# Cross-attention followed by a routed mixture-of-experts feed-forward network, tile by tile

A Trainium2 kernel in raw Bass, and a series of changes to it. Each change is traced through the code, then its result is given.

The kernel handles eight tiles of 512 tokens: normalisation, attention over a short context, residual, second normalisation, top-expert routing and a feed-forward of 16 chunks. Each engine has its own instruction stream and goes through the same order of `step(T, c, odd)` calls in `walk`; one call serves the feed-forward of tile `T`, the attention output and routing of `main = T + 1`, and the projections and scores of `early = T + 2`. The `PROLOGUE` list brings tiles 0 and 1 up to that state. PE multiplies fp32 values as high and low parts into PSUM banks, ACT copies the high part out, DVE subtracts to get the low part, Pool does element products, and SP issues DMAs. Only counted semaphores order the engines, so every reuse of a bank or slot by another engine rests on a wait.

## The inputs

The reference program's inputs, by name, type and shape:

~~~text
x: float32 [16, 256, 128]
ctx_768: float32 [16, 64, 96]
L0_xattn_Wq: float32 [128, 512]
L0_xattn_Wk: float32 [96, 512]
L0_xattn_Wv: float32 [96, 512]
L0_xattn_Wout: float32 [512, 128]
L0_xattn_bout: float32 [128]
L0_ffn_W_router: float32 [128, 8]
L0_ffn_W_gate: float32 [8, 128, 256]
L0_ffn_b_gate: float32 [8, 256]
L0_ffn_W_up: float32 [8, 128, 256]
L0_ffn_b_up: float32 [8, 256]
L0_ffn_W_out: float32 [8, 256, 128]
L0_ffn_b_out: float32 [8, 128]
~~~

## The kernel

This version passes the check below. Parts that the changes do not touch are left out, as marked.

~~~python
from contextlib import ExitStack
import concourse.bass as bass
from concourse import mybir
F32 = mybir.dt.float32
F32R = mybir.dt.float32r
U32 = mybir.dt.uint32
ALU = mybir.AluOpType
ACT = mybir.ActivationFunctionType
AX_X = mybir.AxisListType.X
P = 128
EPS = 1e-5
NORM_EPS = 1e-8
def xattn_moe_kernel(nc, x, ctx_in, Wq, Wk, Wv, Wout, bout, Wr, Wg, bg, Wu, bu, Wo, bo, out):
    NB, SEQ, D = x.shape
    _, J, CD = ctx_in.shape
    INNER = Wq.shape[1]
    DH = 64
    H = INNER // DH
    HP = H // 2
    E, _, M = Wg.shape
    MC = M // P
    TOK = 512
    KT = TOK // P
    BT = TOK // SEQ
    NT = NB * SEQ // TOK
    CH = E * MC
    HB = H // 2
    SCALE = DH ** -0.5
    LAG = 3
    WB_PARTS = ((0, 1), (1, 4), (4, 8))
    NHB = 4
    PAIR = 2 * BT * J
# ... lines 33 to 35 left out
    ctxT_dram = [nc.dram_tensor(f"ctxT_{n}_scratch", (CD, (NT + 1) * BT * J), F32, kind="Internal").ap() for n in ("hi", "lo")]
    w_dram = nc.dram_tensor("expert_weights_scratch", (E, TOK), F32, kind="Internal").ap()
    with ExitStack() as stack:
        def sb(name, shape, dt=F32):
            return stack.enter_context(nc.sbuf_tensor(name, shape, dt))
        def sem(name):
            return stack.enter_context(nc.semaphore(name))
# ... lines 43 to 121 left out
        def gate_sb(c):
            return ffn_tmp[:, c % 2, :]
        def gw_sb(c):
            return ffn_tmp[:, 2 + c % 2, :]
        def h_sb(c):
            return ffn_tmp[:, 4 + c % 2, :]
        def bank(name):
            return stack.enter_context(nc.psum_tensor(name, [P, 512], F32))
# ... lines 130 to 148 left out
        S = {n: sem(n) for n in names}
        def wait(eng, name, value):
            if not isinstance(value, int) or value > 0:
                eng.wait_ge(S[name], value)
        def live(t):
            return t is not None and (not isinstance(t, int) or 0 <= t < NT)
        def first(t):
            return isinstance(t, int) and t == 0
        def prologue(t):
            return isinstance(t, int) and t < 2
        def ahead(t):
            return t if isinstance(t, int) else t % NT
        def walk(eng, step):
            for half, c in PROLOGUE:
                if half == 0:
                    step(-2, c, 0)
                elif half == 1:
                    step(-1, c, 1, early_on=False)
                else:
                    step(-1, c, 1, main_on=False)
            for c in range(5):
                step(0, c, 0)
            with eng.Fori(0, NT // 2 - 1) as pair:
                T = pair * 2
                for c in range(5, CH):
                    step(T, c, 0)
                for c in range(CH):
                    step(T + 1, c, 1)
                for c in range(5):
                    step(T + 2, c, 0)
            for c in range(5, CH):
                step(NT - 2, c, 0)
            for c in range(CH):
                step(NT - 1, c, 1)
            for c in range(5):
                step(NT, c, 0)
        PROLOGUE = ((0, 8), (0, 9), (2, 3), (0, 10), (0, 11), (0, 12), (0, 13), (0, 14), (0, 15), (1, 0), (1, 1), (2, 4), (1, 2), (1, 3), (1, 4), (2, 7), (1, 5), (1, 6), (2, 8), (1, 7), (2, 9), (1, 8), (2, 10), (1, 9), (1, 10), (1, 11), (2, 11), (1, 12), (2, 12), (1, 13), (2, 13), (1, 14), (2, 14), (1, 15), (2, 15))
        def as_f32(ap):
            return ap.bitcast(F32)
        def folded(n):
            return (S_ps, O_ps, gate_ps[0], gate_ps[1])[n][0:CD, :].rearrange("p (q d) -> p q d", d=D)
        def a_bank(tile, q):
            return ((O_ps, S_ps, up_ps[0], up_ps[1]) if prologue(tile) else (O_ps, S_ps) * 2)[q]
        def xT_bank(tile):
            return up_ps[1] if prologue(tile) and not first(tile) else T_ps
        def s_bank(tile, k):
            return up_ps[0] if prologue(tile) and k % 2 else S_ps
        def b_bank(tile, q):
            return gate_ps[q] if prologue(tile) else O_ps
        def pT_bank(tile, k):
            return T_ps if k % 2 == 0 else y_ps if first(tile) else O_ps
        def ot_bank(tile, b):
            return up_ps[0] if first(tile) and b == 1 else O_ps
        block = stack.enter_context(nc.Block())
        @block.sync
        def _(sp):
# ... lines 205 to 224 left out
                         Wu.rearrange("e p m -> p e m")).then_inc(S["ffn_w_loaded"], 16)
            sp.dma_start(ffn_tmp[:, 0:4, :].rearrange("p a n -> p (a n)").rearrange("p (c d) -> p c d", d=D),
                         Wo.rearrange("e (m p) d -> p (e m) d", p=P)).then_inc(S["ffn_w_loaded"], 16)
            sp.wait_ge(S["bo_lo_ready"], 1)
            sp.dma_start(as_f32(bo_hhl[0:2 * E, :]), as_f32(bo_hi[0:2 * E, :])).then_inc(S["bo_ready"], 16)
            sp.dma_start(as_f32(bo_hhl[2 * E:3 * E, :]), as_f32(bo_lo[2 * E:3 * E, :])).then_inc(S["bo_ready"], 16)
            sp.wait_ge(S["prep_ctx_lo"], 2)
            sp.dma_start(ctxT_dram[0][:, 0:NB * J], as_f32(ctxT_hi)).then_inc(S["ctxT_saved"], 16)
            sp.dma_start(ctxT_dram[1][:, 0:NB * J], as_f32(ctxT_lo)).then_inc(S["ctxT_saved"], 16)
            sp.wait_ge(S["ctxT_saved"], 32)
            def step(T, c, odd, main_on=True, early_on=True):
                y_of, main, early = T - 1, T + 1 if main_on else None, T + 2 if early_on else None
                def index(t):
                    return t if isinstance(t, int) else sp.snap(t)
                if c == 4 and live(y_of):
                    at = index(y_of)
                    sp.wait_ge(S["y_added"], y_of + 1)
                    sp.dma_start(out_t[at], y_out[:, :, :]).then_inc(S["y_stored"], 16)
                if c == 7 and live(main) and live(T + 3):
                    at = index(ahead(T + 3))
                    sp.wait_ge(S["x1_ready"], main * 2 + 2)
                    sp.dma_start(x_raw[:, 1 - odd, :, :], x_t[at]).then_inc(S["x_loaded"], 16)
                if c in (8, 10) and live(early):
                    q = (c - 8) // 2
                    sp.wait_ge(S["b_lo_done"], early * 2 + q + 1)
                    wait(sp, "ot_ready", early * 2)
                    for b in range(BT):
                        for par in range(2):
                            for src, dst in ((bs_hi, b_hi), (bs_lo, b_lo)):
                                sp.dma_start(
                                    as_f32(dst[par * J:(par + 1) * J, b, 2 * q:2 * q + 2, :]),
                                    as_f32(src[b * J:(b + 1) * J, 4 * q:4 * q + 4, :]).rearrange(
                                        "p (n r) d -> p n r d", r=2)[:, :, par, :]).then_inc(S["b_moved"], 16)
                if c == 11 and live(early) and live(T + 3) and odd:
                    at = index(ahead(T + 3) * (BT * J))
                    sp.wait_ge(S["b_ready"], early * 2 + 2)
                    cols = slice(at, at + PAIR) if isinstance(T, int) else bass.ds(at, PAIR)
                    sp.dma_start(as_f32(ctxc_hi[:, :]), ctxT_dram[0][:, cols]).then_inc(S["ctxc_loaded"], 16)
                    sp.dma_start(as_f32(ctxc_lo[:, :]), ctxT_dram[1][:, cols]).then_inc(S["ctxc_loaded"], 16)
                if c == 14 and live(main):
                    sp.wait_ge(S["wT_done"], main * 2 + 1)
                    sp.dma_start(w_dram, wT[3 * E:4 * E, :]).then_inc(S["w_saved"], 16)
                    sp.wait_ge(S["w_saved"], main * 16 + 16)
                    if isinstance(main, int) and main == 0:
                        sp.wait_ge(S["w_lo_ready"], 2)
                    for n, (e0, e1) in enumerate(WB_PARTS):
                        if e1 == E:
                            wait(sp, "gw_done", T * CH + CH)
                        sp.dma_start(wb[:, e0:e1, :], w_dram[e0:e1, :].partition_broadcast(P)
                                     ).then_inc(S[f"wb_loaded{n}"], 16)
# ... lines 275 to 279 left out
        def _(pe):
            def mm3(o, w_h, w_l, m_h, m_l, start=True, stop=True):
                nc.tensor.matmul(o, w_h, m_h, start=start, stop=False)
                nc.tensor.matmul(o, w_h, m_l, start=False, stop=False)
                return nc.tensor.matmul(o, w_l, m_h, start=False, stop=stop)
# ... lines 285 to 319 left out
            def a_piece(early, q, ps):
                for i in range(2):
                    h = 2 * q + i
                    last = mm3(ps[:, i * PAIR:(i + 1) * PAIR], m_hi[:, h, :], m_lo[:, h, :], ctxc_hi[:, :], ctxc_lo[:, :])
                last.then_inc(S["a_ready"], 1)
            def xn_T(early):
                pe.wait_ge(S["xn_ready"], early + 1)
                for k in range(KT):
                    last = nc.tensor.transpose(xT_bank(early)[:, k * P:(k + 1) * P], xn[:, k, :], ident[:, :])
                last.then_inc(S["xT_ready"], 1)
# ... lines 330 to 351 left out
            def b_piece(early, odd_tile, q):
                w = slice(odd_tile * P, odd_tile * P + P)
                mm3(b_bank(early, q)[:, :], ctxc_hi[:, w], ctxc_lo[:, w],
                    n_hi[:, 4 * q:4 * q + 4, :].rearrange("p h d -> p (h d)"),
                    n_lo[:, 4 * q:4 * q + 4, :].rearrange("p h d -> p (h d)")).then_inc(S["b_ready"], 1)
            def scores(early, odd_tile, k):
                b = odd_tile * BT + k // 2
                w = slice(k * P, k * P + P)
                mm3(s_bank(early, k)[:, :], xnT_hi[:, w], xnT_lo[:, w], a_hi[:, b, :, :].rearrange("p h j -> p (h j)"),
                    a_lo[:, b, :, :].rearrange("p h j -> p (h j)")).then_inc(S["s_ready"], 1)
            def probs_T(a, k):
                pe.wait_ge(S["norm_done"], a * KT + k + 1)
                for q in range(HP):
                    last = nc.tensor.transpose(pT_bank(a, k)[:, q * P:(q + 1) * P],
                                               probs[:, k, 2 * q:2 * q + 2, :].rearrange("p h j -> p (h j)"),
                                               ident[:, :])
                last.then_inc(S["pT_ready"], 1)
            def attn_out(a, b):
                w = slice(b * SEQ, (b + 1) * SEQ)
                for q in range(HP):
                    last = mm3(ot_bank(a, b)[:, w], b_hi[:, b, q, :], b_lo[:, b, q, :], pT_hi[:, q, w], pT_lo[:, q, w],
                               start=(q == 0), stop=(q == HP - 1))
                last.then_inc(S["ot_ready"], 1)
            def step(T, c, odd, main_on=True, early_on=True):
                y_of, main, early = T - 1, T + 1 if main_on else None, T + 2 if early_on else None
                if live(T):
# ... lines 378 to 381 left out
                    if c == 0 and isinstance(T, int) and T == 0:
                        pe.wait_ge(S["w_lo_ready"], 3)
                        pe.wait_ge(S["w_hi_ready"], 3)
                    wait(pe, "gate_done", n - 1)
                    mm3(gate_ps[c % 2][:, :], wg_hi[:, c, :], wg_lo[:, c, :], rhs_h, rhs_l).then_inc(S["gate_ready"], 1)
                    wait(pe, "h_done", n - 1)
                    mm3(up_ps[c % 2][:, :], wu_hi[:, c, :], wu_lo[:, c, :], rhs_h, rhs_l).then_inc(S["up_ready"], 1)
                t, d = (T, c - LAG) if c >= LAG else (T - 1, c - LAG + CH)
                if live(t):
                    if d == 0:
                        wait(pe, "y_read", t)
                        pe.wait_ge(S["wT_done"], t * 2 + 2)
                        if isinstance(t, int) and t == 0:
                            pe.wait_ge(S["bo_ready"], 32)
                            pe.wait_ge(S["prep_ctx_lo"], 2)
                        nc.tensor.matmul(y_ps[:, :], bo_hhl[:, :], wT_r[0:3 * E, :], start=True, stop=False)
                    pe.wait_ge(S["h_lo_done"], t * CH + d + 1)
                    mm3(y_ps[:, :], wo_hi[:, d, :], wo_lo[:, d, :], h_hi[:, d % NHB, :], h_lo[:, d % NHB, :],
                        start=False, stop=(d == CH - 1)).then_inc(S["down_done"], 1)
                if live(early):
                    if c in (5, 6) and not odd:
                        if c == 5:
                            pe.wait_ge(S["ctxc_loaded"], early * 16)
                            pe.wait_ge(S["ot_read"], early * 2)
                            pe.wait_ge(S["s_sub"], early * KT)
                        else:
                            pe.wait_ge(S["a_lo_done"], early * 2 + 2)
                        for q in (2 * (c - 5), 2 * (c - 5) + 1):
                            a_piece(early, q, a_bank(early, q))
                    if c == 7:
                        if not prologue(early):
                            pe.wait_ge(S["x1_ready"], early * 2)
                        xn_T(early)
                    if 8 <= c < 8 + KT:
                        k = c - 8
                        if k == 0:
                            pe.wait_ge(S["xT_lo"], early + 1)
                            pe.wait_ge(S["a_lo_done"], early * 2 + 4 if not odd else early * 2 + 2)
                        elif not prologue(early):
                            pe.wait_ge(S["s_sub"], early * KT + k)
                        elif k > 1:
                            pe.wait_ge(S["s_sub"], early * KT + k - 1)
                        scores(early, odd, k)
                    if c in (8, 10):
                        q = (c - 8) // 2
                        if prologue(early):
                            pe.wait_ge(S["prep_fold_lo"], 4)
                            wait(pe, "b_lo_done", early * 2)
                        elif q == 0:
                            wait(pe, "ot_read", early * 2)
                        else:
                            pe.wait_ge(S["b_lo_done"], early * 2 + 1)
                        b_piece(early, odd, q)
                if live(main):
                    if c == 0:
                        wait(pe, "wT_done", main * 2)
                        probs_T(main, 1)
                        pe.wait_ge(S["pT_lo_done"], main * KT + 1)
# ... lines 440 to 443 left out
                if live(main):
                    if c == 2:
                        pe.wait_ge(S["b_moved"], main * 256 + 256)
                        pe.wait_ge(S["pT_lo_done"], main * KT + (2 if first(main) else 4))
                        attn_out(main, 0)
                    if c == 4:
# ... lines 450 to 460 left out
                if live(main):
# ... lines 462 to 493 left out
                    if c == 14:
                        pe.wait_ge(S["w_ready"], main + 1)
                        for k in range(KT):
                            last = nc.tensor.transpose(O_ps[0:4 * E, k * P:(k + 1) * P], wst[:, k, :], ident[:, :])
                        last.then_inc(S["wT_ready"], 1)
                if c == 15 and live(early):
                    if first(early):
# ... lines 501 to 505 left out
        def _(act):
            copy = nc.scalar.copy
            act.wait_ge(S["prep_T"], 1)
            copy(y_out[:, :, :].rearrange("p k d -> p (k d)"), gate_ps[0][:, :]).then_inc(S["wqT_read"], 1)
            def fold_hi(n):
                act.wait_ge(S["prep_fold"], n + 1)
                dst = (m_hi, m_hi, n_hi, n_hi)[n][:, :, :].rearrange("p (q r) d -> p r q d", r=2)[:, n % 2, :, :]
                nc.scalar.mul(dst, folded(n), SCALE if n < 2 else 1.0).then_inc(S["prep_fold_hi"], 1)
            def xn_apply(early, odd):
                act.wait_ge(S["ln1_rstd"], early + 1)
                act.wait_ge(S["x_loaded"], early * 16 + 16)
                for k in range(KT):
                    last = nc.scalar.activation(xn[:, k, :], x_raw[:, odd, k, :], ACT.Identity,
                                                bias=nmr[:, k:k + 1], scale=rstd[:, k:k + 1])
                last.then_inc(S["xn_ready"], 1)
            def a_hi_part(early, q):
                act.wait_ge(S["a_ready"], early * 2 + q + 1)
                copy(a_hi[:, :, 2 * q:2 * q + 2, :].rearrange("p b h j -> p h b j"),
                     a_bank(early, q)[:, :].rearrange("p (h b j) -> p h b j", h=2, j=J)).then_inc(S["a_hi_done"], 1)
            def xT_hi_part(early):
                act.wait_ge(S["xT_ready"], early + 1)
                copy(xnT_hi[:, :], xT_bank(early)[:, :]).then_inc(S["xT_hi"], 1)
            fold_hi(0)
            fold_hi(1)
            act.wait_ge(S["prep_ctx_T"], 1)
            copy(ctxc_hi[:, :], up_ps[1][0:CD, 0:PAIR])
            copy(ctxT_hi[:, 0:512], up_ps[1][0:CD, :]).then_inc(S["prep_ctx_hi"], 1)
            xn_apply(0, 0)
            act.wait_ge(S["prep_T"], 3)
            copy(yT_sb[:, 0:HP * CD], up_ps[0][:, 0:HP * CD]).then_inc(S["wvT_read"], 1)
            for q in range(4):
                a_hi_part(0, q)
            xT_hi_part(0)
            act.wait_ge(S["prep_ctx_T"], 2)
            copy(ctxT_hi[:, 512:1024], y_ps[0:CD, :]).then_inc(S["prep_ctx_hi"], 1)
            fold_hi(2)
            fold_hi(3)
            act.wait_ge(S["bgu_T"], 1)
            copy(bgu[:, :, :].rearrange("p a c -> p (a c)"), T_ps[:, 0:2 * CH]).then_inc(S["bgu_ready"], 1)
            act.wait_ge(S["small_loaded"], 64)
            copy(wr_hl[:, 0, :], wr_raw[:, :]).then_inc(S["wr_hi_ready"], 1)
            act.wait_ge(S["bo_loaded"], 48)
            copy(bo_hi[:, :], bo_raw[:, :]).then_inc(S["bo_hi_ready"], 1)
            def hidden_hi(T, c):
                t, d = (T, c - 1) if c >= 1 else (T - 1, CH - 1)
                if live(t):
                    act.wait_ge(S["h_done"], t * CH + d + 1)
                    wait(act, "down_done", t * CH + d - NHB + 1)
                    copy(h_hi[:, d % NHB, :], h_sb(d)).then_inc(S["h_hi_done"], 1)
            def step(T, c, odd, main_on=True, early_on=True):
                y_of, main, early = T - 1, T + 1 if main_on else None, T + 2 if early_on else None
                if c == 3 and live(y_of):
                    act.wait_ge(S["down_done"], y_of * CH + CH)
                    copy(yT_sb[:, :], y_ps[:, :]).then_inc(S["y_read"], 1)
                if live(T):
                    n = T * CH + c
                    act.wait_ge(S["gate_ready"], n + 1)
                    wait(act, "gw_done", n - 1)
                    nc.scalar.activation(gate_sb(c), gate_ps[c % 2][:, :], ACT.Silu, bias=bgu[:, 0, c:c + 1]
                                         ).then_inc(S["gate_done"], 1)
                if c == 12:
                    for i in range(2):
                        if live(early):
                            act.wait_ge(S["s_sub"], early * KT + 2 * i + 2)
                            nc.scalar.activation(probs[:, 2 * i:2 * i + 2, :, :], probs[:, 2 * i:2 * i + 2, :, :],
                                                 ACT.Exp).then_inc(S["exp_done"], 1)
                        if live(main) and i == 0:
                            act.wait_ge(S["logits_ready"], main + 1)
                            nc.scalar.activation(lg_e[:, :, :], lg_d[:, :, :], ACT.Exp).then_inc(S["route_exp"], 1)
                        if i == 0:
                            hidden_hi(T, c)
                elif c not in (1, 14):
                    hidden_hi(T, c)
                if live(main) and c == 14:
                    act.wait_ge(S["wT_ready"], main + 1)
                    wait(act, "w_saved", main * 16)
                    copy(wT[:, :], O_ps[0:4 * E, :]).then_inc(S["wT_done"], 1)
                    copy(wT_r[:, :], O_ps[0:4 * E, :]).then_inc(S["wT_done"], 1)
                if c == 14:
                    hidden_hi(T, c)
                if first(early) and c in (9, 10, 12):
                    if c == 9:
                        act.wait_ge(S["ffn_w_loaded"], 48)
                    w, src = ((wg_hi, wb[:, 0:4, :]), (wu_hi, wb[:, 4:8, :]), (wo_hi, ffn_tmp[:, 0:4, :]))[min(c - 9, 2)]
                    copy(w[:, :, :].rearrange("p c n -> p (c n)"), src.rearrange("p a n -> p (a n)")
                         ).then_inc(S["w_hi_ready"], 1)
                if live(early):
                    if c == 4:
                        xn_apply(early, odd)
                    if c in (5, 6) and not odd:
                        a_hi_part(early, 2 * (c - 5))
                        a_hi_part(early, 2 * (c - 5) + 1)
                    if c == 7:
                        xT_hi_part(early)
                if live(main) and c == 7:
                    act.wait_ge(S["ln2_rstd"], main + 1)
                    for k in range(KT):
                        last = nc.scalar.activation(xn2[:, k, :], x1[:, 1 - odd, k, :], ACT.Identity,
                                                    bias=nmr[:, KT + k:KT + k + 1], scale=rstd[:, KT + k:KT + k + 1])
                    last.then_inc(S["xn2_ready"], 1)
                if live(early):
                    if c in (8, 10):
                        q = (c - 8) // 2
                        act.wait_ge(S["b_ready"], early * 2 + q + 1)
                        wait(act, "b_moved", early * 256)
                        copy(bs_hi[:, 4 * q:4 * q + 4, :].rearrange("p h d -> p (h d)"), b_bank(early, q)[:, :]
                             ).then_inc(S["b_hi_done"], 1)
                for a, k, on in ((early, 0, c == 15), (main, 1, c == 0), (main, 2, c == 0), (main, 3, c == 1)):
                    if on and live(a):
                        act.wait_ge(S["pT_ready"], a * KT + k + 1)
                        if first(a) and k == 0:
                            act.wait_ge(S["ctxT_saved"], 32)
                        copy(pT_hi[:, :, k * P:(k + 1) * P], pT_bank(a, k)[:, :].rearrange("p (q n) -> p q n", q=HP)
                             ).then_inc(S["pT_hi_done"], 1)
                if c == 1:
                    hidden_hi(T, c)
                if live(main):
                    if c in (2, 4):
                        b = (c - 2) // 2
                        act.wait_ge(S["ot_ready"], main * 2 + b + 1)
                        nc.scalar.activation(ot_sb[:, b * SEQ:(b + 1) * SEQ], ot_bank(main, b)[:, b * SEQ:(b + 1) * SEQ], ACT.Identity,
                                             bias=bout_col[:, 0:1]).then_inc(S["ot_read"], 1)
                    if c == 8:
                        act.wait_ge(S["x2T_ready"], main + 1)
                        copy(xn2T_hi[:, 1 - odd, :], T_ps[:, :]).then_inc(S["x2T_hi"], 1)
            walk(act, step)
        @block.gpsimd
        def _(pool):
            nc.gpsimd.memset(ident[:, :], 0.0).then_inc(S["ident_ready"], 1)
            pool.wait_ge(S["ident_ready"], 1)
            nc.gpsimd.affine_select(out=ident[:, :], in_=ident[:, :], compare_op=ALU.not_equal, fill=1.0, base=0,
                                    pattern=[[-1, P]], channel_multiplier=1).then_inc(S["ident_ready"], 1)
            nc.gpsimd.memset(m_half[:, :], -0.5).then_inc(S["half_ready"], 1)
            nc.gpsimd.iota(iota_e[:, :, :], [[0, KT], [1, E]], base=0, channel_multiplier=0,
                           allow_small_or_imprecise_dtypes=True).then_inc(S["iota_ready"], 1)
            pool.wait_ge(S["small_loaded"], 64)
            pool.wait_ge(S["half_ready"], 1)
            def w_lo(n):
                hi, lo, src = ((wg_hi, wg_lo, wb[:, 0:4, :]), (wu_hi, wu_lo, wb[:, 4:8, :]),
                               (wo_hi, wo_lo, ffn_tmp[:, 0:4, :]))[n]
                pool.wait_ge(S["w_hi_ready"], n + 1)
                nc.gpsimd.tensor_tensor(lo[:, :, :].rearrange("p c n -> p (c n)"), src.rearrange("p a n -> p (a n)"),
                                        as_f32(hi[:, :, :].rearrange("p c n -> p (c n)")), ALU.subtract
                                        ).then_inc(S["w_lo_ready"], 1)
            def ln1_rstd(early):
                pool.wait_ge(S["ln1_stats"], early * 4 + 4)
                nc.gpsimd.tensor_tensor(rstd[:, 0:KT], var_eps[:, 0:KT], m_half[:, 0:KT], ALU.pow
                                        ).then_inc(S["ln1_pow"], 1)
                pool.wait_ge(S["ln1_pow"], early + 1)
                nc.gpsimd.tensor_tensor(nmr[:, 0:KT], neg_mean[:, 0:KT], rstd[:, 0:KT], ALU.mult
                                        ).then_inc(S["ln1_rstd"], 1)
            ln1_rstd(0)
            def step(T, c, odd, main_on=True, early_on=True):
                main, early = T + 1 if main_on else None, T + 2 if early_on else None
                if live(early) and c == 4:
                    ln1_rstd(early)
                if live(main) and c == 0:
                    norm(main, 3)
                if live(T):
                    n = T * CH + c
                    for part, (e0, _) in enumerate(WB_PARTS):
                        if c == e0 * MC:
                            pool.wait_ge(S[f"wb_loaded{part}"], T * 16 + 16)
                    pool.wait_ge(S["gate_done"], n + 1)
                    wait(pool, "h_done", n - 1)
                    nc.gpsimd.tensor_tensor(gw_sb(c), gate_sb(c), wb[:, c // MC, :], ALU.mult).then_inc(S["gw_done"], 1)
                if live(early):
                    if first(early) and c == 9:
                        w_lo(0)
                    if c == 13:
                        norm(early, 0)
                    if c == 14:
                        norm(early, 1)
                    if c == 15:
                        norm(early, 2)
                if live(main):
                    if first(main) and c in (1, 2):
                        w_lo(c)
                    if c == 6:
                        w = slice(KT, 2 * KT)
                        pool.wait_ge(S["ln2_stats"], main * 4 + 4)
                        nc.gpsimd.tensor_tensor(rstd[:, w], var_eps[:, w], m_half[:, w], ALU.pow
                                                ).then_inc(S["ln2_pow"], 1)
                        pool.wait_ge(S["ln2_pow"], main + 1)
                        nc.gpsimd.tensor_tensor(nmr[:, w], neg_mean[:, w], rstd[:, w], ALU.mult
                                                ).then_inc(S["ln2_rstd"], 1)
            def norm(a, k):
                pool.wait_ge(S["inv_done"], a * 2 + k // 2 + 1)
                nc.gpsimd.tensor_tensor(probs[:, k, :, :], probs[:, k, :, :],
                                        r_inv[:, k, :].unsqueeze(2).to_broadcast([P, H, J]), ALU.mult
                                        ).then_inc(S["norm_done"], 1)
            walk(pool, step)
        @block.vector
        def _(dve):
            V = nc.vector
            def stats(src, col, ks, base, name):
# ... lines 702 to 714 left out
                V.tensor_tensor(var_eps[:, w], v_eps[:, w], m_sq[:, w], ALU.add).then_inc(S[name], 1)
            def split_lo(lo, full, hi):
                return V.tensor_tensor(lo, full, as_f32(hi), ALU.subtract)
            def a_lo_part(early, q):
                dve.wait_ge(S["a_hi_done"], early * 2 + q + 1)
                w = (slice(None), slice(None), slice(2 * q, 2 * q + 2), slice(None))
                split_lo(a_lo[w].rearrange("p b h j -> p h b j"),
                         a_bank(early, q)[:, :].rearrange("p (h b j) -> p h b j", h=2, j=J),
                         a_hi[w].rearrange("p b h j -> p h b j")).then_inc(S["a_lo_done"], 1)
            def xT_lo_part(early):
                dve.wait_ge(S["xT_hi"], early + 1)
                split_lo(xnT_lo[:, :], xT_bank(early)[:, :], xnT_hi[:, :]).then_inc(S["xT_lo"], 1)
            def ctx_lo(n):
                dve.wait_ge(S["prep_ctx_hi"], n + 1)
                w = slice(n * 512, (n + 1) * 512)
                V.tensor_tensor(ctxT_lo[:, w], (up_ps[1], y_ps)[n][0:CD, :], as_f32(ctxT_hi[:, w]), ALU.subtract
                                ).then_inc(S["prep_ctx_lo"], 1)
            def fold_lo(n):
                dve.wait_ge(S["prep_fold_hi"], n + 1)
                hi, lo = ((m_hi, m_lo), (m_hi, m_lo), (n_hi, n_lo), (n_hi, n_lo))[n]
                hi, lo = (w[:, :, :].rearrange("p (q r) d -> p r q d", r=2)[:, n % 2, :, :] for w in (hi, lo))
                V.scalar_tensor_tensor(lo, folded(n), SCALE if n < 2 else 1.0, as_f32(hi), ALU.mult, ALU.subtract
                                       ).then_inc(S["prep_fold_lo"], 1)
            def ln1_stats(early, odd):
                dve.wait_ge(S["x_loaded"], early * 16 + 16)
                wait(dve, "ln1_rstd", early)
                stats(lambda k: x_raw[:, odd, k, :], 0, range(KT), early * 4, "ln1_stats")
            dve.wait_ge(S["prep_T"], 2)
# ... lines 743 to 762 left out
            ROUTE = 8
            def step(T, c, odd, main_on=True, early_on=True):
# ... lines 765 to 770 left out
                if c == 4 and live(y_of):
                    dve.wait_ge(S["yT_ready"], y_of + 1)
                    V.tensor_tensor(y_out[:, :, :].rearrange("p k d -> p (k d)"), T_ps[:, :],
                                    x1[:, 1 - odd, :, :].rearrange("p k d -> p (k d)"), ALU.add).then_inc(S["y_added"], 1)
                if live(main):
                    if c in (5, 6):
                        b = c - 5
                        dve.wait_ge(S["ott_ready"], main * 2 + b + 1)
                        dve.wait_ge(S["x_loaded"], main * 16 + 16)
                        V.tensor_tensor(x1[:, 1 - odd, 2 * b:2 * b + 2, :],
                                        T_ps[:, b * SEQ:(b + 1) * SEQ].rearrange("p (k d) -> p k d", d=D),
                                        x_raw[:, 1 - odd, 2 * b:2 * b + 2, :], ALU.add).then_inc(S["x1_ready"], 1)
                if live(early):
                    if c == 8 and not first(early):
                        xT_lo_part(early)
                    if c in (6, 7) and not odd:
                        a_lo_part(early, 2 * (c - 6))
                        a_lo_part(early, 2 * (c - 6) + 1)
                    if 9 <= c < 9 + KT:
                        k = c - 9
                        s3 = s_bank(early, k)[:, :].rearrange("p (h j) -> p h j", h=H)
                        dve.wait_ge(S["s_ready"], early * KT + k + 1)
                        V.tensor_reduce(s_max[:, k, :], s3, AX_X, ALU.max).then_inc(S["s_maxed"], 1)
                        dve.wait_ge(S["s_maxed"], early * KT + k + 1)
                        V.tensor_tensor(probs[:, k, :, :], s3, s_max[:, k, :].unsqueeze(2).to_broadcast([P, H, J]),
                                        ALU.subtract).then_inc(S["s_sub"], 1)
                if live(main) and c == 10:
                    dve.wait_ge(S["x2T_hi"], main + 1)
                    split_lo(xn2T_lo[:, 1 - odd, :], T_ps[:, :], xn2T_hi[:, 1 - odd, :]).then_inc(S["x2T_lo"], 1)
                if live(early) and c in (9, 11):
                    q = (c - 9) // 2
                    dve.wait_ge(S["b_hi_done"], early * 2 + q + 1)
                    w = slice(4 * q, 4 * q + 4)
                    split_lo(bs_lo[:, w, :].rearrange("p h d -> p (h d)"), b_bank(early, q)[:, :],
                             bs_hi[:, w, :].rearrange("p h d -> p (h d)")).then_inc(S["b_lo_done"], 1)
                if c == 12:
                    hidden(T, c)
                    hidden_lo(T, c)
                if live(main) and c == 12:
                    at = main * ROUTE
                    o = O_ps[:, 0:KT * 2 * E].rearrange("p (k a e) -> p k a e", k=KT, a=2)
                    dve.wait_ge(S["router_ready"], main + 1)
                    V.tensor_copy(lg_lo[:, :, :], o[:, :, 1, :]).then_inc(S["route_step"], 1)
                    dve.wait_ge(S["route_step"], at + 1)
                    V.tensor_tensor(lg[:, :, :], o[:, :, 0, :], lg_lo[:, :, :], ALU.add).then_inc(S["route_step"], 1)
                    dve.wait_ge(S["route_step"], at + 2)
                    V.tensor_copy(lg_lo[:, :, :], lg[:, :, :])
                    for k in range(KT):
                        last = V.max(top[:, k, :], lg[:, k, :])
                    last.then_inc(S["route_step"], 1)
                    dve.wait_ge(S["route_step"], at + 3)
                    V.tensor_tensor(lg_d[:, :, :], lg[:, :, :], top[:, :, 0:1].to_broadcast([P, KT, E]), ALU.subtract
                                    ).then_inc(S["logits_ready"], 1)
                if live(y_of) and c == 14:
                    dve.wait_ge(S["y_stored"], y_of * 16 + 16)
                if c != 12:
                    hidden(T, c)
                if c != 12:
                    hidden_lo(T, c)
                if live(early) and c == 3:
                    ln1_stats(early, odd)
                if live(main) and c == 6:
                    dve.wait_ge(S["x1_ready"], main * 2 + 2)
                    stats(lambda k: x1[:, 1 - odd, k, :], KT, range(KT), main * 4, "ln2_stats")
                if live(main) and c == 12:
                    at = main * ROUTE
                    for k in range(KT):
                        last = V.max_index(top_at[:, k, :], top[:, k, :], lg[:, k, :])
# ... lines 839 to 871 left out
                    sums(early, c - 13)
            def hidden(T, c):
                t, d = (T, c - 1) if c >= 1 else (T - 1, c - 1 + CH)
                if live(t):
                    dve.wait_ge(S["gw_done"], t * CH + d + 1)
                    dve.wait_ge(S["up_ready"], t * CH + d + 1)
                    wait(dve, "h_lo_done", t * CH + d - 1)
                    V.scalar_tensor_tensor(h_sb(d), up_ps[d % 2][:, :], bgu[:, 1, d:d + 1], gw_sb(d), ALU.add, ALU.mult
                                           ).then_inc(S["h_done"], 1)
            def hidden_lo(T, c):
                t, d = (T, c - 2) if c >= 2 else (T - 1, c - 2 + CH)
                if live(t):
                    dve.wait_ge(S["h_hi_done"], t * CH + d + 1)
                    split_lo(h_lo[:, d % NHB, :], h_sb(d), h_hi[:, d % NHB, :]).then_inc(S["h_lo_done"], 1)
            def sums(a, i):
                w = slice(2 * i, 2 * i + 2)
                dve.wait_ge(S["exp_done"], a * 2 + i + 1)
                V.tensor_reduce(r_sum[:, w, :], probs[:, w, :, :], AX_X, ALU.add).then_inc(S["sums_done"], 1)
                dve.wait_ge(S["sums_done"], a * 2 + i + 1)
                V.reciprocal(r_inv[:, w, :], r_sum[:, w, :]).then_inc(S["inv_done"], 1)
            walk(dve, step)
_INS = ['x', 'ctx_768', 'L0_xattn_Wq', 'L0_xattn_Wk', 'L0_xattn_Wv', 'L0_xattn_Wout', 'L0_xattn_bout',
        'L0_ffn_W_router', 'L0_ffn_W_gate', 'L0_ffn_b_gate', 'L0_ffn_W_up', 'L0_ffn_b_up', 'L0_ffn_W_out',
        'L0_ffn_b_out']
_OUTS = [((16, 256, 128), 'float32')]
def kernel(**inputs):
# ... lines 898 to 903 left out
    for name in _INS:
        a = _np.ascontiguousarray(inputs[name])
        arrays[f"in_{name}_dram"] = a
        args.append(nc.dram_tensor(f"in_{name}_dram", a.shape, _mybir.dt.from_np(a.dtype), kind="ExternalInput").ap())
    for i, (shape, dtype) in enumerate(_OUTS):
        dt = _mybir.dt.from_np(_np.dtype(dtype))
        args.append(nc.dram_tensor(f"out_{i}_dram", shape, dt, kind="ExternalOutput").ap())
# ... lines 911 to 915 left out
~~~

## The check

Each version is built for the chip and then run in the instruction-level simulator with its race detector on. The run must end, and the outputs must be finite and agree with the reference within bounds. A version can fail by a data race (a PSUM bank conflict among them), a semaphore race, a deadlock, NaN or inf, wrong values, a read of memory that it has not written, or a refusal by the build. The simulator fills memory that was never written with NaN and refuses most reads of bytes that still belong to an earlier tile.

## Change 1, to the kernel above

This one passes the check and is taken as given; some later changes start from it.

~~~diff
--- before.py
+++ after.py
@@ -182,7 +182,7 @@
                 step(NT - 1, c, 1)
             for c in range(5):
                 step(NT, c, 0)
-        PROLOGUE = ((0, 8), (0, 9), (2, 3), (0, 10), (0, 11), (0, 12), (0, 13), (0, 14), (0, 15), (1, 0), (1, 1), (2, 4), (1, 2), (1, 3), (1, 4), (2, 7), (1, 5), (1, 6), (2, 8), (1, 7), (2, 9), (1, 8), (2, 10), (1, 9), (1, 10), (1, 11), (2, 11), (1, 12), (2, 12), (1, 13), (2, 13), (1, 14), (2, 14), (1, 15), (2, 15))
+        PROLOGUE = ((0, 8), (0, 9), (2, 3), (0, 10), (0, 11), (0, 12), (2, 4), (2, 7), (0, 13), (0, 14), (0, 15), (1, 0), (1, 1), (1, 2), (1, 3), (1, 4), (1, 5), (1, 6), (2, 8), (2, 9), (1, 7), (2, 10), (2, 11), (1, 8), (2, 12), (1, 9), (1, 10), (1, 11), (2, 13), (1, 12), (1, 13), (2, 14), (1, 14), (1, 15), (2, 15))
         def as_f32(ap):
             return ap.bitcast(F32)
         def folded(n):
@@ -574,14 +574,7 @@
                             nc.scalar.activation(lg_e[:, :, :], lg_d[:, :, :], ACT.Exp).then_inc(S["route_exp"], 1)
                         if i == 0:
                             hidden_hi(T, c)
-                elif c not in (1, 14):
-                    hidden_hi(T, c)
-                if live(main) and c == 14:
-                    act.wait_ge(S["wT_ready"], main + 1)
-                    wait(act, "w_saved", main * 16)
-                    copy(wT[:, :], O_ps[0:4 * E, :]).then_inc(S["wT_done"], 1)
-                    copy(wT_r[:, :], O_ps[0:4 * E, :]).then_inc(S["wT_done"], 1)
-                if c == 14:
+                elif c != 1:
                     hidden_hi(T, c)
                 if first(early) and c in (9, 10, 12):
                     if c == 9:
@@ -628,6 +621,11 @@
                     if c == 8:
                         act.wait_ge(S["x2T_ready"], main + 1)
                         copy(xn2T_hi[:, 1 - odd, :], T_ps[:, :]).then_inc(S["x2T_hi"], 1)
+                    if c == 14:
+                        act.wait_ge(S["wT_ready"], main + 1)
+                        wait(act, "w_saved", main * 16)
+                        copy(wT[:, :], O_ps[0:4 * E, :]).then_inc(S["wT_done"], 1)
+                        copy(wT_r[:, :], O_ps[0:4 * E, :]).then_inc(S["wT_done"], 1)
             walk(act, step)
         @block.gpsimd
         def _(pool):
@@ -805,7 +803,6 @@
                              bs_hi[:, w, :].rearrange("p h d -> p (h d)")).then_inc(S["b_lo_done"], 1)
                 if c == 12:
                     hidden(T, c)
-                    hidden_lo(T, c)
                 if live(main) and c == 12:
                     at = main * ROUTE
                     o = O_ps[:, 0:KT * 2 * E].rearrange("p (k a e) -> p k a e", k=KT, a=2)
@@ -825,8 +822,10 @@
                     dve.wait_ge(S["y_stored"], y_of * 16 + 16)
                 if c != 12:
                     hidden(T, c)
-                if c != 12:
-                    hidden_lo(T, c)
+                t, d = (T, c - 2) if c >= 2 else (T - 1, c - 2 + CH)
+                if live(t):
+                    dve.wait_ge(S["h_hi_done"], t * CH + d + 1)
+                    split_lo(h_lo[:, d % NHB, :], h_sb(d), h_hi[:, d % NHB, :]).then_inc(S["h_lo_done"], 1)
                 if live(early) and c == 3:
                     ln1_stats(early, odd)
                 if live(main) and c == 6:
@@ -878,11 +877,6 @@
                     wait(dve, "h_lo_done", t * CH + d - 1)
                     V.scalar_tensor_tensor(h_sb(d), up_ps[d % 2][:, :], bgu[:, 1, d:d + 1], gw_sb(d), ALU.add, ALU.mult
                                            ).then_inc(S["h_done"], 1)
-            def hidden_lo(T, c):
-                t, d = (T, c - 2) if c >= 2 else (T - 1, c - 2 + CH)
-                if live(t):
-                    dve.wait_ge(S["h_hi_done"], t * CH + d + 1)
-                    split_lo(h_lo[:, d % NHB, :], h_sb(d), h_hi[:, d % NHB, :]).then_inc(S["h_lo_done"], 1)
             def sums(a, i):
                 w = slice(2 * i, 2 * i + 2)
                 dve.wait_ge(S["exp_done"], a * 2 + i + 1)
~~~

## Change 2, to the kernel above

~~~diff
--- before.py
+++ after.py
@@ -182,7 +182,7 @@
                 step(NT - 1, c, 1)
             for c in range(5):
                 step(NT, c, 0)
-        PROLOGUE = ((0, 8), (0, 9), (2, 3), (0, 10), (0, 11), (0, 12), (0, 13), (0, 14), (0, 15), (1, 0), (1, 1), (2, 4), (1, 2), (1, 3), (1, 4), (2, 7), (1, 5), (1, 6), (2, 8), (1, 7), (2, 9), (1, 8), (2, 10), (1, 9), (1, 10), (1, 11), (2, 11), (1, 12), (2, 12), (1, 13), (2, 13), (1, 14), (2, 14), (1, 15), (2, 15))
+        PROLOGUE = ((0, 8), (0, 9), (2, 3), (0, 10), (0, 11), (0, 12), (0, 13), (0, 14), (0, 15), (1, 0), (1, 1), (1, 2), (1, 3), (1, 4), (2, 4), (1, 5), (1, 6), (2, 7), (2, 8), (1, 7), (2, 9), (1, 8), (2, 10), (1, 9), (1, 10), (1, 11), (2, 11), (1, 12), (2, 12), (1, 13), (2, 13), (1, 14), (2, 14), (1, 15), (2, 15))
         def as_f32(ap):
             return ap.bitcast(F32)
         def folded(n):
@@ -231,7 +231,6 @@
             sp.wait_ge(S["prep_ctx_lo"], 2)
             sp.dma_start(ctxT_dram[0][:, 0:NB * J], as_f32(ctxT_hi)).then_inc(S["ctxT_saved"], 16)
             sp.dma_start(ctxT_dram[1][:, 0:NB * J], as_f32(ctxT_lo)).then_inc(S["ctxT_saved"], 16)
-            sp.wait_ge(S["ctxT_saved"], 32)
             def step(T, c, odd, main_on=True, early_on=True):
                 y_of, main, early = T - 1, T + 1 if main_on else None, T + 2 if early_on else None
                 def index(t):
@@ -257,6 +256,8 @@
                                         "p (n r) d -> p n r d", r=2)[:, :, par, :]).then_inc(S["b_moved"], 16)
                 if c == 11 and live(early) and live(T + 3) and odd:
                     at = index(ahead(T + 3) * (BT * J))
+                    if first(main):
+                        sp.wait_ge(S["ctxT_saved"], 32)
                     sp.wait_ge(S["b_ready"], early * 2 + 2)
                     cols = slice(at, at + PAIR) if isinstance(T, int) else bass.ds(at, PAIR)
                     sp.dma_start(as_f32(ctxc_hi[:, :]), ctxT_dram[0][:, cols]).then_inc(S["ctxc_loaded"], 16)
@@ -679,8 +680,8 @@
                     if c == 15:
                         norm(early, 2)
                 if live(main):
-                    if first(main) and c in (1, 2):
-                        w_lo(c)
+                    if first(main) and c in (1, 7):
+                        w_lo(1 if c == 1 else 2)
                     if c == 6:
                         w = slice(KT, 2 * KT)
                         pool.wait_ge(S["ln2_stats"], main * 4 + 4)
~~~

The change reorders `PROLOGUE`, moves SP's wait on `ctxT_saved` into the `ctxc` reload under `first(main)`, and runs `w_lo(2)` at `c == 7`. Two things are to be checked: whether every read of `ctxT_dram` is ordered after both stores into it, and whether `w_lo(2)` finishes reading `ffn_tmp` and raises `w_lo_ready` before tile 0's FFN depends on it.

Each store into `ctxT_dram` adds 16 to `ctxT_saved`; at 32 both have landed, as the Trainium skill's page "DMA: Bandwidth & Descriptors" says of full counts. The first reload is `(2, 11)`. There `main_on=False` makes `main` None, so `first(main)` is false and the moved wait is not issued. SP has passed `(2, 8)` by then, where it waits for `b_lo_done` at 1 * 2 + 0 + 1 = 3. DVE raises that behind `b_hi_done` at 3, which ACT raises at `(2, 8)`, after its own `act.wait_ge(S["ctxT_saved"], 32)` at `(0, 15)`. The reload is therefore behind both stores, and later reloads follow it on SP.

`w_lo(2)` at `(1, 7)` waits for `w_hi_ready` at 3, raised at `(0, 12)`, and gives Pool's third `w_lo_ready`. PE's chunk 0 waits for 3 before its gate matmul. `gate_sb(0)` needs `gate_ready` and `gw_sb(0)` needs `gate_done`, so slots 0 to 3 of `ffn_tmp` are rewritten only after the read. SP's wait for 2 covers the two splits that read `wb`. In the list only `(2, 4)` and `(2, 7)` move, both later and still in order ahead of `(2, 8)`, so tile 1's writes to `xn` and `up_ps[1]` come later than before and still ahead of their readers.

Verdict: it passes the check.

Result: the version passed the check.

## Change 3, on top of change 1

~~~diff
--- before.py
+++ after.py
@@ -182,7 +182,10 @@
                 step(NT - 1, c, 1)
             for c in range(5):
                 step(NT, c, 0)
-        PROLOGUE = ((0, 8), (0, 9), (2, 3), (0, 10), (0, 11), (0, 12), (2, 4), (2, 7), (0, 13), (0, 14), (0, 15), (1, 0), (1, 1), (1, 2), (1, 3), (1, 4), (1, 5), (1, 6), (2, 8), (2, 9), (1, 7), (2, 10), (2, 11), (1, 8), (2, 12), (1, 9), (1, 10), (1, 11), (2, 13), (1, 12), (1, 13), (2, 14), (1, 14), (1, 15), (2, 15))
+        PROLOGUE = ((0, 7), (0, 8), (2, 3), (0, 9), (0, 10), (0, 11), (0, 12), (0, 13), (0, 14), (0, 15), (1, 0),
+                    (2, 4), (1, 1), (2, 6), (1, 2), (1, 3), (1, 4), (1, 5), (1, 6), (2, 7), (1,
+                    7), (2, 8), (1, 8), (2, 9), (1, 9), (1, 10), (1, 11), (2, 10), (2, 11), (1,
+                    12), (2, 12), (1, 13), (2, 13), (1, 14), (2, 14), (1, 15), (2, 15))
         def as_f32(ap):
             return ap.bitcast(F32)
         def folded(n):
@@ -408,12 +411,12 @@
                             pe.wait_ge(S["a_lo_done"], early * 2 + 2)
                         for q in (2 * (c - 5), 2 * (c - 5) + 1):
                             a_piece(early, q, a_bank(early, q))
-                    if c == 7:
+                    if c == 6:
                         if not prologue(early):
                             pe.wait_ge(S["x1_ready"], early * 2)
                         xn_T(early)
-                    if 8 <= c < 8 + KT:
-                        k = c - 8
+                    if 7 <= c < 7 + KT:
+                        k = c - 7
                         if k == 0:
                             pe.wait_ge(S["xT_lo"], early + 1)
                             pe.wait_ge(S["a_lo_done"], early * 2 + 4 if not odd else early * 2 + 2)
@@ -588,7 +591,7 @@
                     if c in (5, 6) and not odd:
                         a_hi_part(early, 2 * (c - 5))
                         a_hi_part(early, 2 * (c - 5) + 1)
-                    if c == 7:
+                    if c == 6:
                         xT_hi_part(early)
                 if live(main) and c == 7:
                     act.wait_ge(S["ln2_rstd"], main + 1)
@@ -779,13 +782,13 @@
                                         T_ps[:, b * SEQ:(b + 1) * SEQ].rearrange("p (k d) -> p k d", d=D),
                                         x_raw[:, 1 - odd, 2 * b:2 * b + 2, :], ALU.add).then_inc(S["x1_ready"], 1)
                 if live(early):
-                    if c == 8 and not first(early):
+                    if c == 7 and not first(early):
                         xT_lo_part(early)
-                    if c in (6, 7) and not odd:
+                    if c in (6, 7) and not odd and not first(early):
                         a_lo_part(early, 2 * (c - 6))
                         a_lo_part(early, 2 * (c - 6) + 1)
-                    if 9 <= c < 9 + KT:
-                        k = c - 9
+                    if 8 <= c < 8 + KT:
+                        k = c - 8
                         s3 = s_bank(early, k)[:, :].rearrange("p (h j) -> p h j", h=H)
                         dve.wait_ge(S["s_ready"], early * KT + k + 1)
                         V.tensor_reduce(s_max[:, k, :], s3, AX_X, ALU.max).then_inc(S["s_maxed"], 1)
@@ -803,6 +806,7 @@
                              bs_hi[:, w, :].rearrange("p h d -> p (h d)")).then_inc(S["b_lo_done"], 1)
                 if c == 12:
                     hidden(T, c)
+                    hidden_lo(T, c)
                 if live(main) and c == 12:
                     at = main * ROUTE
                     o = O_ps[:, 0:KT * 2 * E].rearrange("p (k a e) -> p k a e", k=KT, a=2)
@@ -822,10 +826,8 @@
                     dve.wait_ge(S["y_stored"], y_of * 16 + 16)
                 if c != 12:
                     hidden(T, c)
-                t, d = (T, c - 2) if c >= 2 else (T - 1, c - 2 + CH)
-                if live(t):
-                    dve.wait_ge(S["h_hi_done"], t * CH + d + 1)
-                    split_lo(h_lo[:, d % NHB, :], h_sb(d), h_hi[:, d % NHB, :]).then_inc(S["h_lo_done"], 1)
+                if c != 12:
+                    hidden_lo(T, c)
                 if live(early) and c == 3:
                     ln1_stats(early, odd)
                 if live(main) and c == 6:
@@ -877,6 +879,11 @@
                     wait(dve, "h_lo_done", t * CH + d - 1)
                     V.scalar_tensor_tensor(h_sb(d), up_ps[d % 2][:, :], bgu[:, 1, d:d + 1], gw_sb(d), ALU.add, ALU.mult
                                            ).then_inc(S["h_done"], 1)
+            def hidden_lo(T, c):
+                t, d = (T, c - 2) if c >= 2 else (T - 1, c - 2 + CH)
+                if live(t):
+                    dve.wait_ge(S["h_hi_done"], t * CH + d + 1)
+                    split_lo(h_lo[:, d % NHB, :], h_sb(d), h_hi[:, d % NHB, :]).then_inc(S["h_lo_done"], 1)
             def sums(a, i):
                 w = slice(2 * i, 2 * i + 2)
                 dve.wait_ge(S["exp_done"], a * 2 + i + 1)
~~~

The change moves the early tile's `xn_T`, `scores` and their ACT and DVE counterparts one step earlier, shifts `PROLOGUE` to match, skips `a_lo_part` for the first tile and restores `hidden_lo`. Two things are to be checked: whether the PE's `x1_ready` wait at `c == 6` can be met without later PE work, and whether `a_lo_done` reaches four before `scores(0, 0, 0)` without the skipped calls.

In the version it starts from, PE's even step at `c == 6` already waits in its early block for `a_lo_done` at `early * 2 + 2`. DVE raises that count in its own `c == 6`, behind the second `x1` add, which waits for `ott_ready` at `main * 2 + 2`. In that passing version PE has therefore issued the `ott_ready` work before this block. The new wait stands behind the old one and asks for `x1_ready` at `early * 2`, equal to `main * 2 + 2`: both adds and nothing later. The odd step runs the same body, and tiles 0 and 1 skip the wait through `prologue(early)`.

`scores(0, 0, 0)` now comes at `(0, 7)` and waits for `a_lo_done` at 4. The old list had no half-0 entry with `c` of 6 or 7, half-2 entries are odd, and the same wait stood at `(0, 8)`; so all four counts come before the walk. `not first(early)` keeps DVE's `(0, 7)` from adding two more and from reading `up_ps[0]` and `up_ps[1]` again. Tile 2 then waits for 6, which is 4 plus its first two parts.

Verdict: it passes the check.

Result: the version passed the check.

## Change 4, on top of change 1

~~~diff
--- before.py
+++ after.py
@@ -182,7 +182,7 @@
                 step(NT - 1, c, 1)
             for c in range(5):
                 step(NT, c, 0)
-        PROLOGUE = ((0, 8), (0, 9), (2, 3), (0, 10), (0, 11), (0, 12), (2, 4), (2, 7), (0, 13), (0, 14), (0, 15), (1, 0), (1, 1), (1, 2), (1, 3), (1, 4), (1, 5), (1, 6), (2, 8), (2, 9), (1, 7), (2, 10), (2, 11), (1, 8), (2, 12), (1, 9), (1, 10), (1, 11), (2, 13), (1, 12), (1, 13), (2, 14), (1, 14), (1, 15), (2, 15))
+        PROLOGUE = ((0, 8), (0, 9), (2, 3), (0, 10), (0, 11), (0, 12), (0, 13), (0, 14), (0, 15), (1, 0), (2, 4), (1, 1), (2, 7), (1, 2), (1, 3), (1, 4), (1, 5), (1, 6), (2, 8), (1, 7), (2, 9), (1, 8), (2, 10), (1, 9), (1, 10), (1, 11), (2, 11), (1, 12), (2, 12), (1, 13), (2, 13), (1, 14), (2, 14), (1, 15), (2, 15))
         def as_f32(ap):
             return ap.bitcast(F32)
         def folded(n):
@@ -877,6 +877,11 @@
                     wait(dve, "h_lo_done", t * CH + d - 1)
                     V.scalar_tensor_tensor(h_sb(d), up_ps[d % 2][:, :], bgu[:, 1, d:d + 1], gw_sb(d), ALU.add, ALU.mult
                                            ).then_inc(S["h_done"], 1)
+            def hidden_lo(T, c):
+                t, d = (T, c - 2) if c >= 2 else (T - 1, c - 2 + CH)
+                if live(t):
+                    dve.wait_ge(S["h_hi_done"], t * CH + d + 1)
+                    split_lo(h_lo[:, d % NHB, :], h_sb(d), h_hi[:, d % NHB, :]).then_inc(S["h_lo_done"], 1)
             def sums(a, i):
                 w = slice(2 * i, 2 * i + 2)
                 dve.wait_ge(S["exp_done"], a * 2 + i + 1)
~~~

The change moves entries of `PROLOGUE`, placing `(2, 4)` and `(2, 7)` around `(1, 1)`, and adds a `hidden_lo` function beside the inline split in the DVE step. Two things are to be checked: whether each chunk's `h_lo` split runs once per `h_lo_done` count, and whether `up_ps[1]` keeps tile 1's transpose from `(2, 7)` until `xT_lo_part` reads it at `(2, 8)`.

The version it starts from defines no `hidden_lo`, so its DVE step contains no call of that name, and the diff adds the `def` without a call. The split that runs is the inline one. Steps `c` = 2 to 15 give `d` = 0 to 13 of `T`, and `c` = 0 and 1 give `d` = 14 and 15 of `T - 1`. That is 16 splits and 16 increments per tile; `step(NT, c, 0)` supplies the last two. PE's wait for `t * CH + d + 1` thus stands for chunk `d`.

At `(2, 7)` `xn_T(1)` writes `xT_bank(1)`, which is `up_ps[1]`. The earlier user, `a_bank(0, 3)`, is read out, since PE waited for `a_lo_done` at 4 at `(0, 8)`. Up to `(2, 8)` the list runs `(1, 2)` to `(1, 6)` with `T` = -1. The `up_ps[c % 2]` matmuls sit under `live(T)`, `attn_out` uses `O_ps` and `up_ps[0]`, and the `x1` adds read `T_ps`. At `(2, 8)` PE waits for `xT_lo` at 2, so the feed-forward's first write to `up_ps[1]` comes after `xT_lo_part(1)`.

Verdict: it passes the check.

Result: the version passed the check.
